# A change to a kernel

A Trainium2 kernel in raw Bass. Each change is traced through the code before it is run; then its result is given, and at the end why.

## The inputs

From the reference program:

~~~python
kernel_name = 'mk_recurrent_d1_jaxref_r8_d7aa6b'
~~~

The reference program's inputs, by name, type and shape:

~~~text
L0_attn_x: float32 [16, 512, 128]
L0_attn_conv_w: float32 [128, 1, 4]
L0_attn_conv_b: float32 [128]
L0_attn_W_r: float32 [128, 128]
L0_attn_b_r: float32 [128]
L0_attn_W_i: float32 [128, 128]
L0_attn_b_i: float32 [128]
L0_attn_log_a: float32 [128]
L0_attn_W_out: float32 [128, 128]
L0_attn_gamma: float32 [128]
L0_ffn_wqkv: float32 [2, 128, 1536]
L0_ffn_q_scale: float32 [2, 64]
L0_ffn_k_scale: float32 [2, 64]
L0_ffn_wo: float32 [2, 512, 128]
L0_ffn_ln_g: float32 [2, 128]
L0_ffn_ln_b: float32 [2, 128]
L0_ffn_w1: float32 [2, 128, 682]
L0_ffn_b1: float32 [2, 682]
L0_ffn_w2: float32 [2, 341, 128]
L0_ffn_b2: float32 [2, 128]
~~~

## The kernel

This version passes the check below.

~~~python
from contextlib import ExitStack
import numpy as np
import concourse.bass as bass
from concourse import mybir
F32 = mybir.dt.float32
BF16 = mybir.dt.bfloat16
ALU = mybir.AluOpType
ACT = mybir.ActivationFunctionType
AX = mybir.AxisListType.X
NB, L, D = 16, 512, 128
TPB = L // 128
NT = NB * TPB
DEPTH, HEADS, DH, WIN = 2, 8, 64, 64
INNER = HEADS * DH
HID = 341
CH = [(0, 128), (128, 128), (256, 85)]
LN_EPS = 1e-5
RMS_EPS = 1e-6
LN2 = 0.6931471805599453
class Queue:
    def __init__(self, sem):
        self.sem, self.items, self.count, self.seen, self.last = sem, [], 0, {}, None
    def wait(self, *toks):
        for t in toks:
            if t is not None and self.seen.get(id(t[0]), 0) < t[1]:
                self.seen[id(t[0])] = t[1]
                self.items.append(lambda e, t=t: e.wait_ge(t[0], t[1]))
    def put(self, ins):
        self.items.append(ins)
    def run(self, ins, *waits):
        self.wait(*waits)
        self.count += 1
        self.last = (self.sem, self.count)
        self.items.append(lambda e: ins(e).then_inc(self.sem, 1))
        return self.last
    def emit(self, e):
        for i in self.items:
            i(e)
class Dma:
    def __init__(self, sem):
        self.sem, self.count = sem, 0
    def start(self, q, out, in_, *waits):
        q.wait(*waits)
        self.count += 16
        q.put(lambda e: e.dma_start(out, in_).then_inc(self.sem, 16))
        return (self.sem, self.count)
def mm(out, lhsT, rhs, start=True, stop=True):
    return lambda e: e.matmul(out, lhsT, rhs, start=start, stop=stop, skip_group_check=True)
def tr(out, in_, ident):
    return lambda e: e.transpose(out, in_, ident)
def act(out, in_, f, **kw):
    return lambda e: e.activation(out, in_, f, **kw)
def tt(out, a, b, op):
    return lambda e: e.tensor_tensor(out, a, b, op)
def ts(out, a, s1, s2, op0, op1=None):
    if op1 is None:
        return lambda e: e.tensor_scalar(out, a, s1, None, op0)
    return lambda e: e.tensor_scalar(out, a, s1, s2, op0, op1)
def stt(out, a, s, b, op0, op1):
    return lambda e: e.scalar_tensor_tensor(out, a, s, b, op0, op1)
def cp(out, a):
    return lambda e: e.tensor_copy(out, a)
def zero(out, v=0.0):
    return lambda e: e.memset(out, v)
def program(nc, d, out):
    ctx = ExitStack()
    with ctx:
        def sb(name, shape, dt=F32):
            return ctx.enter_context(nc.sbuf_tensor(name, shape, dt))
        def sem(name):
            return ctx.enter_context(nc.semaphore(name))
        pe, sc, ve, po, sp = (Queue(sem(n)) for n in ("s_pe", "s_act", "s_dve", "s_pool", "s_sp"))
        X = sb("X", [128, NB * L])
        A = sb("A", [128, NB * L])
        B = sb("B", [128, NB * L])
        wqkv = sb("wqkv", [128, DEPTH, 3 * INNER])
        wo = sb("wo", [128, DEPTH, 4, 128])
        w1 = sb("w1", [128, DEPTH, 2 * HID])
        w2 = sb("w2", [128, DEPTH, 3, 128])
        wr = sb("wr", [128, 3, 128])
        tabl = sb("tabl", [128, 2, TPB, 2, DH])
        cols = sb("cols", [128, 32])
        gam = sb("gam", [128, 128])
        idf = sb("idf", [128, 128])
        idb = sb("idb", [128, 128], BF16)
        avg = sb("avg", [128, 128])
        mask = sb("mask", [128, 2, 512], BF16)
        cst = sb("cst", [128, 8])
        ab = sb("ab", [128, 16])
        st = sb("st", [128, 4, 6])
        mv = sb("mv", [128, TPB, 2])
        rst = sb("rst", [128, TPB])
        ro = sb("ro", [128, TPB])
        ss = sb("ss", [128, 16])
        rr = sb("rr", [128, 16])
        nm = sb("nm", [128, 8])
        den = sb("den", [128, 8])
        rden = sb("rden", [128, 8])
        t1 = sb("t1", [128, 1024])
        t3 = sb("t3", [128, 1024])
        t2 = sb("t2", [128, 1024])
        P = sb("P", [128, 8, 128])
        PT = sb("PT", [128, 8, 128])
        qbd = sb("qbd", [128, 8, 128])
        kT = sb("kT", [128, 4, 64 + L])
        Vn = sb("Vn", [128, TPB, INNER])
        Vs = sb("Vs", [128, TPB, INNER])
        oT = sb("oT", [128, 4, L])
        side = sb("side", [128, 3, L])
        hT = sb("hT", [128, 2, L])
        h2 = sb("h2", [128, L])
        sq = sb("sq", [128, L])
        rsd = sb("rsd", [128, L])
        ps = ctx.enter_context(nc.psum_tensor("ps", [128, 8, 512], F32))
        CB, BR, BI, LA, CW = (cols[:, i:i + 1] for i in range(5))
        cw = [cols[:, 4 + j:5 + j] for j in range(4)]
        def lcol(l, j):
            return cols[:, 8 + 9 * l + j:9 + 9 * l + j]
        one, eps_ln, eps_rms, ln2x8, mln2 = (cst[:, i:i + 1] for i in range(5))
        ld = Dma(sem("s_ld"))
        lw = Dma(sem("s_lw"))
        lt = Dma(sem("s_tab"))
        lq = Dma(sem("s_qks"))
        ring = [Dma(sem(f"s_x{i}")) for i in range(2)]
        xd = d["x"].rearrange("b (t p) d -> b p t d", p=128)
        od = out.rearrange("b (t p) d -> b p t d", p=128)
        def load_x(b, buf, *waits):
            return ring[b % 2].start(sp, buf.rearrange("p (t d) -> p t d", t=TPB), xd[b], *waits)
        xr = [side[:, 0, :], side[:, 1, :]]
        xnb = side[:, 2, :]
        xtok = {0: load_x(0, xr[0])}
        for t_, n in ((cols, "cols"), (idf, "idf")):
            small = ld.start(sp, t_[:], d[n])
        xtok[1] = load_x(1, xr[1])
        for t_, n in ((wqkv, "wqkv"), (idb, "idb"), (mask, "mask"), (avg, "avg"), (wo, "wo"),
                      (w1, "w1"), (w2, "w2"), (wr, "wr")):
            big = lw.start(sp, t_[:], d[n])
        big = lw.start(sp, gam[:], d["gamma"].partition_broadcast(128))
        for i, v in enumerate((1.0, LN_EPS, RMS_EPS, 8 * LN2, -LN2)):
            ve.run(zero(cst[:, i:i + 1], v))
        ve.run(zero(qbd[:]))
        ve.run(zero(kT[:, :, 0:64]))
        ve.run(zero(Vs[0:64, 0, :]))
        ve.run(zero(hT[64:128, :, 0:1]))
        consts = ve.run(zero(h2[64:128, 0:1]))
        def barrier():
            toks = [q.last for q in (pe, sc, ve, po) if q.last]
            for q in (pe, sc, ve, po, sp):
                q.wait(*toks)
        ATTN = "natural_log_exp_and_others"
        sc.put(lambda e: e.preload_act_table_set(ATTN))
        sc.wait(consts)
        ax, ez, u, dd, lnu, ru, half, nx, mx = (ab[:, i:i + 1] for i in range(9))
        hbr, hbi = ab[:, 9:10], ab[:, 10:11]
        k = ve.run(ts(nx, LA, -1.0, None, ALU.mult), small)
        k = ve.run(tt(ax, LA, nx, ALU.max), k)
        k = sc.run(act(ez, ax, ACT.Exp, scale=-1.0), k)
        k = ve.run(ts(u, ez, 1.0, None, ALU.add), k)
        k2 = sc.run(act(lnu, u, ACT.Ln), k)
        k = ve.run(ts(dd, u, -1.0, None, ALU.add), k)
        k = ve.run(tt(dd, ez, dd, ALU.subtract), k)
        ve.run(ts(mx, nx, 0.0, None, ALU.max))
        k = ve.run(lambda e: e.reciprocal(ru, u), k)
        k = ve.run(stt(dd, dd, ru, lnu, ALU.mult, ALU.add), k, k2)
        k = ve.run(tt(dd, dd, mx, ALU.add), k)
        decay = ve.run(ts(half, dd, -4.0, None, ALU.mult), k)
        ve.run(ts(hbr, BR, 0.5, None, ALU.mult))
        ve.run(ts(hbi, BI, 0.5, None, ALU.mult))
        ghalf = ve.run(ts(gam[:], gam[:], 0.5, None, ALU.mult), big)
        F = {}
        def ln_stats(b):
            xb = xr[b % 2].rearrange("p (t d) -> p t d", t=TPB)
            ve.wait(xtok[b])
            for t in range(TPB):
                k = ve.run(lambda e, t=t: e.bn_stats(st[:, t, :], xb[:, t, :]))
            ve.wait(k, F.get(("ln", b - 1)))
            for t in range(TPB):
                k = ve.run(lambda e, t=t: e.bn_aggr(mv[:, t, :], st[:, t, :]))
            k = sc.run(act(rst[:], mv[:, :, 1], ACT.Ln, bias=eps_ln), k, F.get(("nrm", b - 1)))
            F["ln", b] = sc.run(act(rst[:], rst[:], ACT.Exp, scale=-0.5), k)
        def ln_apply(b):
            xb = xr[b % 2].rearrange("p (t d) -> p t d", t=TPB)
            ve.wait(F["ln", b], F.get(("tx", b - 1)))
            for t in range(TPB):
                k = ve.run(ts(xnb[:, t * 128:(t + 1) * 128], xb[:, t, :], mv[:, t, 0:1], rst[:, t:t + 1],
                              ALU.subtract, ALU.mult))
            F["nrm", b] = k
            if b + 2 < NB:
                xtok[b + 2] = load_x(b + 2, xr[b % 2], k)
        def ln_turn(b, bank, *waits):
            pe.wait(F["nrm", b], small, *waits)
            for t in range(TPB):
                k = pe.run(tr(ps[:, bank, t * 128:(t + 1) * 128], xnb[:, t * 128:(t + 1) * 128], idf[:]))
            F["tx", b] = k
            F["x", b] = sc.run(act(X[:, b * L:(b + 1) * L], ps[:, bank, :], ACT.Copy), k)
            return F["x", b]
        def conv(b, part):
            x, y = X[:, b * L:(b + 1) * L], A[:, b * L:(b + 1) * L]
            if part == 0:
                k = ve.run(ts(y, x, cw[3], CB, ALU.mult, ALU.add), F["x", b])
                F["cv", b] = ve.run(stt(y[:, 1:], x[:, :L - 1], cw[2], y[:, 1:], ALU.mult, ALU.add), k)
            else:
                k = ve.run(stt(y[:, 2:], x[:, :L - 2], cw[1], y[:, 2:], ALU.mult, ALU.add), F["cv", b])
                F["cv", b] = ve.run(stt(y[:, 3:], x[:, :L - 3], cw[0], y[:, 3:], ALU.mult, ALU.add), k)
        wk = [side[:, 0, :], side[:, 1, :]]
        def rec_decay(b):
            r, w = B[:, b * L:(b + 1) * L], wk[b % 2]
            F["a", b] = sc.run(act(r, r, ACT.Exp, scale=half, bias=half), decay)
            F["a2", b] = po.run(tt(w, r, r, ALU.mult), F["a", b], F.get(("in", b - 2)), F.get(("sum", b - 2)))
        def rec_root(b):
            w = wk[b % 2]
            k = ve.run(ts(w, w, 1.0, -1.0, ALU.min, ALU.mult), F["a2", b])
            k = sc.run(act(w, w, ACT.Ln, bias=one), k)
            F["rt", b] = sc.run(act(w, w, ACT.Exp, scale=0.5, bias=mln2), k)
        def rec_input(b):
            a = A[:, b * L:(b + 1) * L]
            F["in", b] = po.run(tt(a, a, wk[b % 2], ALU.mult), F["rt", b])
        def rec_scan(b):
            a, r = A[:, b * L:(b + 1) * L], B[:, b * L:(b + 1) * L]
            F["hs", b] = ve.run(lambda e: e.tensor_tensor_scan(a, r, a, 0.0, ALU.mult, ALU.add), F["in", b])
        def rec_out(b, bank, *waits):
            a = A[:, b * L:(b + 1) * L]
            pe.wait(F["hs", b], *waits)
            for t in range(TPB):
                k = pe.run(mm(ps[:, bank, t * 128:(t + 1) * 128], a[:, t * 128:(t + 1) * 128], wr[:, 2, :]))
            F["out", b] = sc.run(act(a, ps[:, bank, :], ACT.Copy), k)
            return F["out", b]
        def rec_square(b):
            F["sqo", b] = sc.run(act(xnb, A[:, b * L:(b + 1) * L], ACT.Square), F["out", b], F.get(("sum", b - 1)))
        def rec_sum(b):
            k = ve.run(lambda e: e.tensor_reduce(ro[:], xnb.rearrange("p (t d) -> p t d", t=TPB), AX, ALU.add),
                       F["sqo", b], F.get(("s", b - 1)))
            F["sum", b] = k
            k = sc.run(act(ro[:], ro[:], ACT.Ln, scale=1.0 / D, bias=eps_rms), k)
            F["rms", b] = sc.run(act(ro[:], ro[:], ACT.Exp, scale=-0.5), k)
        def rec_scale(b):
            ve.wait(F["rms", b], ghalf)
            for t in range(TPB):
                a = A[:, b * L + t * 128:b * L + (t + 1) * 128]
                F["s", b] = ve.run(stt(a, a, ro[:, t:t + 1], gam[:], ALU.mult, ALU.mult))
        ln_stats(0)
        ln_apply(0)
        ln_turn(0, 7)
        vs_lo = [Dma(sem(f"s_vl{t}")) for t in range(TPB)]
        vs_hi = [Dma(sem(f"s_vh{t}")) for t in range(TPB)]
        for l in range(DEPTH):
            if l:
                sc.put(lambda e: e.preload_act_table_set(ATTN))
            qv = t2[:, 0:256].rearrange("p (i s e) -> p i s e", i=2, s=2)
            tb = lt.start(sp, tabl[:], d["tab"])
            for i, n in enumerate(("q_scale", "k_scale")):
                lq.start(sp, qv[:, i, 0, :], d[n][l].partition_broadcast(128))
                lq.start(sp, qv[:, i, 1, 0:32], d[n][l, 32:64].partition_broadcast(128))
                qt = lq.start(sp, qv[:, i, 1, 32:64], d[n][l, 0:32].partition_broadcast(128))
            for i in range(2):
                for s in range(2):
                    k = ve.run(tt(tabl[:, i, :, s, :], tabl[:, i, :, s, :],
                                  qv[:, i, s, :].unsqueeze(1).to_broadcast([128, TPB, DH]), ALU.mult), qt, tb)
            tabk = k
            T = {}
            tq = [t1, t3]
            def vbank(i):
                return 2 if i % 2 else 7
            def obank(i):
                return vbank(i + 4)
            def shift_in(b):
                x = X[:, b * L:(b + 1) * L]
                h = hT[:, b % 2, :]
                free = T.get(("vm", 4 * b - 5))
                ve.run(cp(h[0:64, :], x[0:64, :]), free, F["x", b])
                T["h", b] = ve.run(cp(h[64:128, 1:L], x[64:128, 0:L - 1]))
            def turn_qk(i):
                c0 = tq[i % 2][:]
                pe.wait(T["tn", i], T.get(("PT", i - 1)))
                for bank in (5, 6):
                    for c in range(4):
                        m = 4 * (bank - 5) + c
                        k = pe.run(tr(ps[:, bank, c * 128:(c + 1) * 128], c0[:, m * 128:(m + 1) * 128], idf[:]))
                    T["tp", i, bank] = k
                T["tqk", i] = k
            def keep_qk(i):
                t = i % TPB
                src = ps[:, 5, :].rearrange("p (g q) -> p g q", q=64)
                sc.run(act(qbd[0:64, :, 0:64], src[0:64], ACT.Copy), T["tp", i, 5], T.get(("sim", i - 1)))
                T["qk", i] = sc.run(act(qbd[64:128, :, 64:128], src[64:128], ACT.Copy))
                T["kt", i] = ve.run(cp(kT[:, :, 64 + t * 128:64 + (t + 1) * 128],
                                       ps[:, 6, :].rearrange("p (c q) -> p c q", c=4)), T["tp", i, 6],
                                    T.get(("sim", i - 1)))
            def qk_proj(i):
                b, t = divmod(i, TPB)
                h = hT[:, b % 2, t * 128:(t + 1) * 128]
                pe.wait(T["h", b], T.get(("t2", i - 1)), big)
                for n in range(2):
                    k = pe.run(mm(ps[:, n, :], h, wqkv[:, l, n * 512:(n + 1) * 512]))
                T["qkv", i] = k
            def square(i):
                s2 = t2[:].rearrange("p (h e) -> p h e", e=DH)
                s16 = ps[:, 0:2, :].rearrange("p i (h e) -> p (i h) e", e=DH)
                k = sc.run(act(s2, s16, ACT.Square), T["qkv", i], T.get(("add", i - 1)), tabk)
                k = ve.run(lambda e: e.tensor_reduce(ss[:], s2, AX, ALU.add), k, T.get(("rr", i - 1)))
                T["ss", i] = ve.run(ts(ss[:], ss[:], 1e-24, None, ALU.max), k)
            def rotate(i):
                t = i % TPB
                r1 = tq[i % 2]
                qk = ps[:, 0:2, :].rearrange("p i (h e) -> p i h e", e=DH)
                o1 = r1[:].rearrange("p (i h e) -> p i h e", i=2, e=DH)
                o2 = t2[:].rearrange("p (i h e) -> p i h e", i=2, e=DH)
                C = tabl[:, :, t, 0, :].unsqueeze(2).to_broadcast([128, 2, HEADS, DH])
                S = tabl[:, :, t, 1, :]
                ve.run(tt(o1, qk, C, ALU.mult), tabk, T.get(("tqk", i - 2)))
                for s in range(2):
                    k = ve.run(tt(o2[:, :, :, 32 * s:32 * s + 32], qk[:, :, :, 32 - 32 * s:64 - 32 * s],
                                  S[:, :, 32 * s:32 * s + 32].unsqueeze(2).to_broadcast([128, 2, HEADS, 32]), ALU.mult))
                T["t2", i] = k
                T["add", i] = po.run(tt(r1[:], r1[:], t2[:], ALU.add), k)
            def v_proj(i):
                b, t = divmod(i, TPB)
                h = hT[:, b % 2, t * 128:(t + 1) * 128]
                pe.wait(T["h", b], T.get(("v", i - 1)), T.get(("o", i - 4)))
                T["vm", i] = pe.run(mm(ps[:, vbank(i), :], h, wqkv[:, l, 1024:1536]))
            def keep_v(i):
                t = i % TPB
                T["v", i] = sc.run(act(Vn[:, t, :], ps[:, vbank(i), :], ACT.Copy), T["vm", i], T.get(("av", i - 4)),
                                   T.get(("vs", i - 4)), T.get(("vslo", i - 3)))
                shift_v(i)
            def shift_v(i):
                t = i % TPB
                if t > 0:
                    T["vslo", i] = vs_lo[t].start(sp, Vs[0:64, t, :], Vn[64:128, t - 1, :], T["v", i], T.get(("av", i - 4)))
                T["vs", i] = vs_hi[t].start(sp, Vs[64:128, t, :], Vn[0:64, t, :], T["v", i], T.get(("av", i - 4)))
            def norm_rt(i):
                k = sc.run(act(rr[:], ss[:], ACT.Ln, scale=65536.0), T["ss", i], T.get(("tn", i - 1)))
                T["rr", i] = sc.run(act(rr[:], rr[:], ACT.Exp, scale=-0.5, bias=ln2x8), k)
            def scale_qk(i):
                v = tq[i % 2][:].rearrange("p (h e) -> p h e", e=DH)
                T["tn", i] = po.run(tt(v, v, rr[:].unsqueeze(2).to_broadcast([128, 16, DH]), ALU.mult),
                                    T["add", i], T["rr", i])
            def turn_p(i):
                pe.wait(T["pn", i], T.get(("qk", i + 1)), T.get(("kt", i + 1)))
                for g in range(8):
                    k = pe.run(tr(ps[:, 5 + g // 4, (g % 4) * 128:(g % 4 + 1) * 128], P[:, g, :], idf[:]))
                T["tp2", i] = k
            def keep_p(i):
                T["PT", i] = sc.run(act(PT[:], ps[:, 5:7, :].rearrange("p s (g q) -> p (s g) q", g=4), ACT.Copy),
                                    T["tp2", i], T.get(("av", i - 1)))
            def sims(i):
                t = i % TPB
                pe.wait(T["qk", i], T["kt", i], T.get(("e", i - 1)))
                for s in range(2):
                    pe.put(mm(ps[:, 3 + s, :], idb[:], mask[:, min(t, 1), :], True, False))
                    for c in (2 * s, 2 * s + 1):
                        for w in range(2):
                            g = 2 * c + w
                            k0 = t * 128 + w * 64
                            k = pe.run(mm(ps[:, 3 + s, (g % 4) * 128:(g % 4 + 1) * 128], qbd[:, g, :],
                                          kT[:, c, k0:k0 + 128], False, True))
                T["sim", i] = k
            def row_max(i):
                S8 = ps[:, 3:5, :].rearrange("p s (g k) -> p (s g) k", g=4)
                T["nm", i] = ve.run(lambda e: e.tensor_reduce(nm[:], S8, AX, ALU.max, negate=True),
                                    T["sim", i], T.get(("e", i - 1)))
            def exps(i):
                sc.wait(T["nm", i], T.get(("tp2", i - 1)), T.get(("pn", i - 1)))
                for g in range(8):
                    k = sc.run(act(P[:, g, :], ps[:, 3 + g // 4, (g % 4) * 128:(g % 4 + 1) * 128], ACT.Exp,
                                   bias=nm[:, g:g + 1], accum_out=den[:, g:g + 1]))
                T["e", i] = k
            def normalise(i):
                k = ve.run(lambda e: e.reciprocal(rden[:], den[:]), T["e", i])
                T["pn", i] = ve.run(tt(P[:], P[:], rden[:].unsqueeze(2).to_broadcast([128, 8, 128]), ALU.mult), k)
            def attend(i):
                b, t = divmod(i, TPB)
                pe.wait(T["PT", i], T["v", i], T["vs", i], T.get(("vslo", i)), T.get(("o", i - 1)), T.get(("v", i + 2)), T.get("misc"))
                for c in range(4):
                    for w in range(2):
                        for hh in range(2):
                            V = Vn if w else Vs
                            h = 2 * c + hh
                            k = pe.run(mm(ps[64 * hh:64 * hh + 64, obank(i), c * 128 + w * 64:c * 128 + w * 64 + 64],
                                          V[:, t, h * DH:(h + 1) * DH], PT[:, 2 * c + w, 64 * hh:64 * hh + 64]))
                T["av", i] = k
            def keep_o(i):
                b, t = divmod(i, TPB)
                T["o", i] = sc.run(act(oT[:, :, t * 128:(t + 1) * 128],
                                       ps[:, obank(i), :].rearrange("p (c q) -> p c q", c=4), ACT.Copy),
                                   T["av", i], T.get(("wo", b - 1)))
            def proj(b, z):
                pe.wait(T["o", 4 * b + 3], T.get(("v", min(z + 2, NT - 1))))
                for c in range(4):
                    k = pe.run(mm(ps[:, obank(z), :], wo[:, l, c, :], oT[:, c, :], c == 0, c == 3))
                T["wo", b] = k
                x = X[:, b * L:(b + 1) * L]
                k = ve.run(tt(x, ps[:, obank(z), :], x, ALU.add), k)
                T["misc"] = k
                ve.run(cp(h2[0:64, :], x[0:64, :]), k, T.get(("hn", b - 1)))
                T["h2", b] = ve.run(cp(h2[64:128, 1:L], x[64:128, 0:L - 1]))
            def mean(b, z):
                k = pe.run(mm(ps[:, obank(z), :], avg[:], h2[:]), T["h2", b], T.get(("v", min(z + 2, NT - 1))),
                           T.get(("o", min(z - 2, NT - 1))))
                T["misc"] = T["hc", b] = ve.run(tt(sq[:], h2[:], ps[:, obank(z), :], ALU.subtract), k, T.get(("hn", b - 1)))
                T["sq", b] = sc.run(act(rsd[:], sq[:], ACT.Square), T["hc", b], T.get(("hn", b - 1)))
            def var(b, z):
                l9 = lcol(l, 0), lcol(l, 1)
                k = pe.run(mm(ps[:, obank(z), :], avg[:], rsd[:]), T["sq", b], T.get(("v", min(z + 2, NT - 1))),
                           T.get(("o", min(z - 2, NT - 1))), T["misc"])
                k = sc.run(act(rsd[:], ps[:, obank(z), :], ACT.Ln, bias=eps_ln), k)
                T["misc"] = k
                k = sc.run(act(rsd[:], rsd[:], ACT.Exp, scale=-0.5), k)
                hn = B[:, b * L:(b + 1) * L]
                k = ve.run(tt(hn, sq[:], rsd[:], ALU.mult), k)
                T["hn", b] = ve.run(ts(hn, hn, l9[0], l9[1], ALU.mult, ALU.add), k)
            def side_work(l, i):
                def at(f, first, *args):
                    b, r = divmod(i - first, 4)
                    if r == 0 and 0 <= b < NB:
                        f(b, *args)
                if l == 0:
                    at(conv, 0, 0)
                    at(conv, 1, 1)
                    if i % 4 < 2 and i // 4 + 1 < NB:
                        (ln_stats, ln_apply)[i % 4](i // 4 + 1)
                else:
                    at(rec_decay, 0)
                    at(rec_root, 1)
                    at(rec_input, 2)
                    at(rec_scan, 3)
                    at(rec_square, 7)
                    at(rec_sum, 8)
                    at(rec_scale, 9)
            shift_in(0)
            for i in range(NT + 9):
                j, n = i - 2, i - 3
                if 0 <= j < NT:
                    turn_qk(j)
                    keep_qk(j)
                if 0 <= n < NT:
                    normalise(n)
                if 0 <= i - 1 < NT:
                    keep_v(i - 1)
                if 0 <= n - 1 < NT:
                    keep_o(n - 1)
                if i < NT:
                    qk_proj(i)
                    square(i)
                    norm_rt(i)
                    if i % TPB == 3 and i // TPB + 1 < NB:
                        shift_in(i // TPB + 1)
                if i >= 7 and (i - 7) % 4 == 0 and (i - 7) // 4 < NB:
                    proj((i - 7) // 4, n)
                if i >= 8 and (i - 8) % 4 == 0 and (i - 8) // 4 < NB:
                    mean((i - 8) // 4, n)
                if i >= 9 and (i - 9) % 4 == 0 and (i - 9) // 4 < NB:
                    var((i - 9) // 4, n)
                if i % 4 == 2:
                    b = i // 4 + 1 if l == 0 else i // 4 - 1
                    if 0 <= b < NB:
                        T["misc"] = (ln_turn if l == 0 else rec_out)(
                            b, obank(n), T.get(("v", min(i - 1, NT - 1))), T.get(("o", min(n - 2, NT - 1))), T.get("misc"))
                if 0 <= j < NT:
                    sims(j)
                    row_max(j)
                if i < NT:
                    rotate(i)
                    scale_qk(i)
                side_work(l, i)
                if 0 <= n < NT:
                    turn_p(n)
                    keep_p(n)
                if 0 <= j < NT:
                    exps(j)
                if i < NT:
                    v_proj(i)
                if 0 <= n < NT:
                    attend(n)
            barrier()
            gl = [t1[:, 0:512], t1[:, 512:1024], t2[:, 0:512]]
            hh = [P[:].rearrange("p g q -> p (g q)"), PT[:].rearrange("p g q -> p (g q)")]
            hx = [[hh[0][:, 0:512], hh[0][:, 512:1024], t2[:, 512:1024]],
                  [hh[1][:, 0:512], hh[1][:, 512:1024], rsd[:]]]
            ti = [t3[:, 0:512], t3[:, 512:1024]]
            U = {}
            def up(b):
                hn = B[:, b * L:(b + 1) * L]
                for j, (o, n) in enumerate(CH):
                    kg = pe.run(mm(ps[0:n, 3 + j, :], w1[:, l, HID + o:HID + o + n], hn), U.get(("g", j)))
                    ka = pe.run(mm(ps[0:n, j, :], w1[:, l, o:o + n], hn), U.get(("a", j)))
                    U["g", j] = sc.run(act(gl[j][0:n, :], ps[0:n, 3 + j, :], ACT.Gelu, bias=lcol(l, 6 + j)[0:n, :]),
                                       kg, U.get(("a", j)))
                    U["a", j] = ve.run(stt(hx[b % 2][j][0:n, :], ps[0:n, j, :], lcol(l, 3 + j)[0:n, :],
                                           gl[j][0:n, :], ALU.add, ALU.mult), ka, U["g", j], U.get(("y", b - 2)))
                U["h", b] = U["a", 2]
                U["hn", b] = ka
            def down(b):
                pe.wait(U["h", b], U.get(("x", b - 1)))
                for j, (o, n) in enumerate(CH):
                    k = pe.run(mm(ps[:, 6, :], w2[0:n, l, j, :], hx[b % 2][j][0:n, :], j == 0, j == 2))
                U["y", b] = k
                x = X[:, b * L:(b + 1) * L]
                F["x", b] = U["x", b] = ve.run(stt(x, ps[:, 6, :], lcol(l, 2), x, ALU.add, ALU.add), k)
            def gates(b):
                xc, r = A[:, b * L:(b + 1) * L], B[:, b * L:(b + 1) * L]
                k = pe.run(mm(ps[:, 7, :], wr[:, 0, :], xc), F["cv", b], U.get(("ti", b - 1)), big)
                F["r", b] = k = sc.run(act(r, ps[:, 7, :], ACT.Tanh, scale=0.5, bias=hbr), k, U["hn", b])
                U["gr"] = k
            def gates2(b):
                xc = A[:, b * L:(b + 1) * L]
                k = pe.run(mm(ps[:, 7, :], wr[:, 1, :], xc), U["gr"])
                U["ti", b] = k = sc.run(act(ti[b % 2], ps[:, 7, :], ACT.Tanh, scale=0.5, bias=hbi), k, U.get(("xi", b - 2)))
                U["xi", b] = ve.run(stt(xc, ti[b % 2], 1.0, xc, ALU.add, ALU.mult), k)
            xe = [oT[:, 0, :], oT[:, 1, :]]
            ge = [oT[:, 2, :], oT[:, 3, :]]
            def end_turn(b):
                x = X[:, b * L:(b + 1) * L]
                pe.wait(U["x", b], U.get(("sy", b - 1)))
                for t in range(TPB):
                    k = pe.run(tr(ps[:, 7, t * 128:(t + 1) * 128], x[:, t * 128:(t + 1) * 128], idf[:]))
                U["th", b] = sc.run(act(ge[b % 2], ps[:, 7, :], ACT.Tanh, scale=0.5), k, U.get(("st", b - 2)))
            def end_out(b):
                g = ge[b % 2]
                k = ve.run(stt(g, g, 1.0, ps[:, 7, :], ALU.add, ALU.mult), U["th", b])
                U["sy", b] = k
                k = ve.run(tt(g, g, A[:, b * L:(b + 1) * L], ALU.mult), k, F["s", b])
                k = ve.run(tt(g, g, xe[b % 2], ALU.add), k, xtok[b])
                U["st", b] = st_out[b % 2].start(sp, od[b], g.rearrange("p (t d) -> p t d", t=TPB), k)
                if b + 2 < NB:
                    xtok[b + 2] = load_x(b + 2, xe[b % 2], k)
            if l:
                st_out = [Dma(sem(f"s_o{i}")) for i in range(2)]
                for b in range(2):
                    xtok[b] = load_x(b, xe[b])
            for b in range(NB + 3):
                if b < NB:
                    up(b)
                if 0 <= b - 1 < NB:
                    if l == 0:
                        gates(b - 1)
                    down(b - 1)
                    if l == 0:
                        gates2(b - 1)
                if l and 0 <= b - 2 < NB:
                    end_turn(b - 2)
                    end_out(b - 2)
            barrier()
        last = {i: U["st", NB - 2 + i] for i in range(2)}
        sp.wait(*last.values())
        block = ctx.enter_context(nc.Block())
        @block.tensor
        def _(e):
            pe.emit(e)
        @block.scalar
        def _(e):
            sc.emit(e)
        @block.vector
        def _(e):
            ve.emit(e)
        @block.gpsimd
        def _(e):
            po.emit(e)
        @block.sync
        def _(e):
            sp.emit(e)
def constants():
    f = np.float32
    half = np.arange(0, DH, 2, dtype=f)
    inv = (f(1.0) / np.power(f(10000.0), half / f(DH), dtype=f)).astype(f)
    t = np.arange(L, dtype=f)
    fr = (t[:, None] * inv[None, :]).astype(f)
    fr = np.concatenate([fr, fr], -1).astype(np.float64)
    base = (half + f(0.4 * DH)) / f(1.4 * DH)
    power = (t - f(L // 2)) / f(WIN // 2)
    scale = np.power(base[None, :].astype(np.float64), power[:, None].astype(np.float64))
    scale = np.concatenate([scale, scale], -1)
    cos, sin = np.cos(fr), np.sin(fr)
    sgn = np.concatenate([-np.ones(32), np.ones(32)])[None, :]
    tab = np.stack([np.stack([8 * cos * scale, 8 * sin * scale * sgn], 1),
                    np.stack([cos / scale, sin / scale * sgn], 1)], 0)
    tab = tab.reshape(2, TPB, 128, 2, DH).transpose(2, 0, 1, 3, 4).astype(f)
    q = np.arange(64)[:, None]
    k = np.arange(128)[None, :]
    ok = (k >= q) & (k <= q + 64)
    first = ok & (k >= 64)
    mask = np.zeros((2, 2, 64, 2, 2, 128), f)
    for v in range(2):
        for w in range(2):
            good = first if (v == 0 and w == 0) else ok
            mask[v, :, :, :, w, :] = np.where(good, 0.0, -1e30)[None, :, None, :]
    mask = mask.reshape(2, 128, 512).transpose(1, 0, 2)
    eye = np.eye(128, dtype=f)
    return tab, mask, eye
def kernel(**inputs):
    import ml_dtypes
    import concourse.bacc as bacc
    from concourse.bass_utils import run_bass_kernel_spmd as run
    a = {n.split("_", 2)[2]: np.ascontiguousarray(v) for n, v in inputs.items()}
    tab, mask, eye = constants()
    cols = np.zeros((128, 32), np.float32)
    cols[:, 0], cols[:, 1], cols[:, 2], cols[:, 3] = a["conv_b"], a["b_r"], a["b_i"], a["log_a"]
    cols[:, 4:8] = a["conv_w"][:, 0, :]
    w2 = np.zeros((128, DEPTH, 3, 128), np.float32)
    for l in range(DEPTH):
        c = cols[:, 8 + 9 * l:17 + 9 * l]
        c[:, 0], c[:, 1], c[:, 2] = a["ln_g"][l], a["ln_b"][l], a["b2"][l]
        for j, (o, n) in enumerate(CH):
            c[:n, 3 + j] = a["b1"][l, o:o + n]
            c[:n, 6 + j] = a["b1"][l, HID + o:HID + o + n]
            w2[:n, l, j, :] = a["w2"][l, o:o + n, :]
    feed = {
        "x": a["x"], "cols": cols, "idf": eye, "idb": eye.astype(ml_dtypes.bfloat16),
        "mask": mask.astype(ml_dtypes.bfloat16), "avg": np.full((128, 128), 1.0 / D, np.float32), "tab": tab,
        "wr": np.stack([a["W_r"].T, a["W_i"].T, a["W_out"].T], 1),
        "wqkv": a["wqkv"].transpose(1, 0, 2), "w1": a["w1"].transpose(1, 0, 2), "w2": w2,
        "wo": a["wo"].reshape(DEPTH, 4, 128, 128).transpose(2, 0, 1, 3),
        "gamma": a["gamma"], "q_scale": a["q_scale"], "k_scale": a["k_scale"],
    }
    feed = {n: np.ascontiguousarray(v) for n, v in feed.items()}
    nc = bacc.Bacc("TRN2", target_bir_lowering=False, num_devices=1)
    d = {n: nc.dram_tensor(f"in_{n}", v.shape, mybir.dt.from_np(v.dtype), kind="ExternalInput").ap() for n, v in feed.items()}
    out = nc.dram_tensor("out_0", (NB, L, D), F32, kind="ExternalOutput").ap()
    program(nc, d, out)
    r = run(nc, [{f"in_{n}": v for n, v in feed.items()}], core_ids=[0])
    return r.results[0]["out_0"]
~~~

## The check

Each version is built for the chip and then run in the instruction-level simulator with its race detector on. The run must end, and the outputs must be finite and agree with the reference within bounds. A version can fail by a data race, a semaphore race, a deadlock, NaN or inf, wrong values, a read of memory that it has not written, or a refusal by the build. The simulator fills memory that was never written with NaN and refuses most reads of bytes that still belong to an earlier tile.

## Change 1, to the kernel above

~~~diff
--- before.py
+++ after.py
@@ -173,10 +173,12 @@
             ve.wait(xtok[b])
             for t in range(TPB):
                 k = ve.run(lambda e, t=t: e.bn_stats(st[:, t, :], xb[:, t, :]))
-            ve.wait(k, F.get(("ln", b - 1)))
+            ve.wait(k, F.get(("ln", b - 1)), F.get(("nrm", b - 1)))
             for t in range(TPB):
                 k = ve.run(lambda e, t=t: e.bn_aggr(mv[:, t, :], st[:, t, :]))
-            k = sc.run(act(rst[:], mv[:, :, 1], ACT.Ln, bias=eps_ln), k, F.get(("nrm", b - 1)))
+            F["st", b] = k
+        def ln_root(b):
+            k = sc.run(act(rst[:], mv[:, :, 1], ACT.Ln, bias=eps_ln), F["st", b], F.get(("nrm", b - 1)))
             F["ln", b] = sc.run(act(rst[:], rst[:], ACT.Exp, scale=-0.5), k)
         def ln_apply(b):
             xb = xr[b % 2].rearrange("p (t d) -> p t d", t=TPB)
@@ -192,7 +194,9 @@
             for t in range(TPB):
                 k = pe.run(tr(ps[:, bank, t * 128:(t + 1) * 128], xnb[:, t * 128:(t + 1) * 128], idf[:]))
             F["tx", b] = k
-            F["x", b] = sc.run(act(X[:, b * L:(b + 1) * L], ps[:, bank, :], ACT.Copy), k)
+            F["lnbank", b] = bank
+        def ln_keep(b):
+            F["x", b] = sc.run(act(X[:, b * L:(b + 1) * L], ps[:, F["lnbank", b], :], ACT.Copy), F["tx", b])
             return F["x", b]
         def conv(b, part):
             x, y = X[:, b * L:(b + 1) * L], A[:, b * L:(b + 1) * L]
@@ -206,11 +210,15 @@
         def rec_decay(b):
             r, w = B[:, b * L:(b + 1) * L], wk[b % 2]
             F["a", b] = sc.run(act(r, r, ACT.Exp, scale=half, bias=half), decay)
+        def rec_a2(b):
+            r, w = B[:, b * L:(b + 1) * L], wk[b % 2]
             F["a2", b] = po.run(tt(w, r, r, ALU.mult), F["a", b], F.get(("in", b - 2)), F.get(("sum", b - 2)))
         def rec_root(b):
             w = wk[b % 2]
-            k = ve.run(ts(w, w, 1.0, -1.0, ALU.min, ALU.mult), F["a2", b])
-            k = sc.run(act(w, w, ACT.Ln, bias=one), k)
+            F["a2n", b] = ve.run(ts(w, w, 1.0, -1.0, ALU.min, ALU.mult), F["a2", b])
+        def rec_root2(b):
+            w = wk[b % 2]
+            k = sc.run(act(w, w, ACT.Ln, bias=one), F["a2n", b])
             F["rt", b] = sc.run(act(w, w, ACT.Exp, scale=0.5, bias=mln2), k)
         def rec_input(b):
             a = A[:, b * L:(b + 1) * L]
@@ -223,7 +231,9 @@
             pe.wait(F["hs", b], *waits)
             for t in range(TPB):
                 k = pe.run(mm(ps[:, bank, t * 128:(t + 1) * 128], a[:, t * 128:(t + 1) * 128], wr[:, 2, :]))
-            F["out", b] = sc.run(act(a, ps[:, bank, :], ACT.Copy), k)
+            F["mmo", b], F["obank", b] = k, bank
+        def rec_keep(b):
+            F["out", b] = sc.run(act(A[:, b * L:(b + 1) * L], ps[:, F["obank", b], :], ACT.Copy), F["mmo", b])
             return F["out", b]
         def rec_square(b):
             F["sqo", b] = sc.run(act(xnb, A[:, b * L:(b + 1) * L], ACT.Square), F["out", b], F.get(("sum", b - 1)))
@@ -231,7 +241,8 @@
             k = ve.run(lambda e: e.tensor_reduce(ro[:], xnb.rearrange("p (t d) -> p t d", t=TPB), AX, ALU.add),
                        F["sqo", b], F.get(("s", b - 1)))
             F["sum", b] = k
-            k = sc.run(act(ro[:], ro[:], ACT.Ln, scale=1.0 / D, bias=eps_rms), k)
+        def rec_rms(b):
+            k = sc.run(act(ro[:], ro[:], ACT.Ln, scale=1.0 / D, bias=eps_rms), F["sum", b])
             F["rms", b] = sc.run(act(ro[:], ro[:], ACT.Exp, scale=-0.5), k)
         def rec_scale(b):
             ve.wait(F["rms", b], ghalf)
@@ -239,8 +250,12 @@
                 a = A[:, b * L + t * 128:b * L + (t + 1) * 128]
                 F["s", b] = ve.run(stt(a, a, ro[:, t:t + 1], gam[:], ALU.mult, ALU.mult))
         ln_stats(0)
+        ln_root(0)
         ln_apply(0)
         ln_turn(0, 7)
+        ln_keep(0)
+        ln_stats(1)
+        ln_root(1)
         vs_lo = [Dma(sem(f"s_vl{t}")) for t in range(TPB)]
         vs_hi = [Dma(sem(f"s_vh{t}")) for t in range(TPB)]
         for l in range(DEPTH):
@@ -271,18 +286,19 @@
                 T["h", b] = ve.run(cp(h[64:128, 1:L], x[64:128, 0:L - 1]))
             def turn_qk(i):
                 c0 = tq[i % 2][:]
-                pe.wait(T["tn", i], T.get(("PT", i - 1)))
+                pe.wait(T["tn", i], T.get(("PT", i - 2)))
                 for bank in (5, 6):
                     for c in range(4):
                         m = 4 * (bank - 5) + c
                         k = pe.run(tr(ps[:, bank, c * 128:(c + 1) * 128], c0[:, m * 128:(m + 1) * 128], idf[:]))
                     T["tp", i, bank] = k
                 T["tqk", i] = k
-            def keep_qk(i):
-                t = i % TPB
+            def keep_q(i):
                 src = ps[:, 5, :].rearrange("p (g q) -> p g q", q=64)
                 sc.run(act(qbd[0:64, :, 0:64], src[0:64], ACT.Copy), T["tp", i, 5], T.get(("sim", i - 1)))
                 T["qk", i] = sc.run(act(qbd[64:128, :, 64:128], src[64:128], ACT.Copy))
+            def keep_k(i):
+                t = i % TPB
                 T["kt", i] = ve.run(cp(kT[:, :, 64 + t * 128:64 + (t + 1) * 128],
                                        ps[:, 6, :].rearrange("p (c q) -> p c q", c=4)), T["tp", i, 6],
                                     T.get(("sim", i - 1)))
@@ -296,23 +312,30 @@
             def square(i):
                 s2 = t2[:].rearrange("p (h e) -> p h e", e=DH)
                 s16 = ps[:, 0:2, :].rearrange("p i (h e) -> p (i h) e", e=DH)
-                k = sc.run(act(s2, s16, ACT.Square), T["qkv", i], T.get(("add", i - 1)), tabk)
-                k = ve.run(lambda e: e.tensor_reduce(ss[:], s2, AX, ALU.add), k, T.get(("rr", i - 1)))
+                T["s2", i] = sc.run(act(s2, s16, ACT.Square), T["qkv", i], T.get(("add", i - 1)), tabk)
+            def norm_sum(i):
+                s2 = t2[:].rearrange("p (h e) -> p h e", e=DH)
+                k = ve.run(lambda e: e.tensor_reduce(ss[:], s2, AX, ALU.add), T["s2", i], T.get(("rr", i - 1)))
                 T["ss", i] = ve.run(ts(ss[:], ss[:], 1e-24, None, ALU.max), k)
-            def rotate(i):
+            def rotate(i, part):
                 t = i % TPB
                 r1 = tq[i % 2]
                 qk = ps[:, 0:2, :].rearrange("p i (h e) -> p i h e", e=DH)
                 o1 = r1[:].rearrange("p (i h e) -> p i h e", i=2, e=DH)
                 o2 = t2[:].rearrange("p (i h e) -> p i h e", i=2, e=DH)
-                C = tabl[:, :, t, 0, :].unsqueeze(2).to_broadcast([128, 2, HEADS, DH])
+                if part == 0:
+                    C = tabl[:, :, t, 0, :].unsqueeze(2).to_broadcast([128, 2, HEADS, DH])
+                    ve.run(tt(o1, qk, C, ALU.mult), T["s2", i], T.get(("tqk", i - 2)))
+                    return
                 S = tabl[:, :, t, 1, :]
-                ve.run(tt(o1, qk, C, ALU.mult), tabk, T.get(("tqk", i - 2)))
                 for s in range(2):
                     k = ve.run(tt(o2[:, :, :, 32 * s:32 * s + 32], qk[:, :, :, 32 - 32 * s:64 - 32 * s],
-                                  S[:, :, 32 * s:32 * s + 32].unsqueeze(2).to_broadcast([128, 2, HEADS, 32]), ALU.mult))
+                                  S[:, :, 32 * s:32 * s + 32].unsqueeze(2).to_broadcast([128, 2, HEADS, 32]), ALU.mult),
+                               T["ss", i])
                 T["t2", i] = k
-                T["add", i] = po.run(tt(r1[:], r1[:], t2[:], ALU.add), k)
+            def add_qk(i):
+                r1 = tq[i % 2]
+                T["add", i] = po.run(tt(r1[:], r1[:], t2[:], ALU.add), T["t2", i])
             def v_proj(i):
                 b, t = divmod(i, TPB)
                 h = hT[:, b % 2, t * 128:(t + 1) * 128]
@@ -345,8 +368,9 @@
                                     T["tp2", i], T.get(("av", i - 1)))
             def sims(i):
                 t = i % TPB
-                pe.wait(T["qk", i], T["kt", i], T.get(("e", i - 1)))
+                pe.wait(T["qk", i], T["kt", i])
                 for s in range(2):
+                    pe.wait(T.get(("e", i - 1, s)))
                     pe.put(mm(ps[:, 3 + s, :], idb[:], mask[:, min(t, 1), :], True, False))
                     for c in (2 * s, 2 * s + 1):
                         for w in range(2):
@@ -354,20 +378,24 @@
                             k0 = t * 128 + w * 64
                             k = pe.run(mm(ps[:, 3 + s, (g % 4) * 128:(g % 4 + 1) * 128], qbd[:, g, :],
                                           kT[:, c, k0:k0 + 128], False, True))
+                    T["sim", i, s] = k
                 T["sim", i] = k
-            def row_max(i):
-                S8 = ps[:, 3:5, :].rearrange("p s (g k) -> p (s g) k", g=4)
-                T["nm", i] = ve.run(lambda e: e.tensor_reduce(nm[:], S8, AX, ALU.max, negate=True),
-                                    T["sim", i], T.get(("e", i - 1)))
+            def row_max(i, s):
+                S4 = ps[:, 3 + s, :].rearrange("p (g k) -> p g k", g=4)
+                T["nm", i, s] = ve.run(lambda e: e.tensor_reduce(nm[:, 4 * s:4 * s + 4], S4, AX, ALU.max, negate=True),
+                                       T["sim", i, s], T.get(("e", i - 1, s)))
             def exps(i):
-                sc.wait(T["nm", i], T.get(("tp2", i - 1)), T.get(("pn", i - 1)))
-                for g in range(8):
-                    k = sc.run(act(P[:, g, :], ps[:, 3 + g // 4, (g % 4) * 128:(g % 4 + 1) * 128], ACT.Exp,
-                                   bias=nm[:, g:g + 1], accum_out=den[:, g:g + 1]))
-                T["e", i] = k
+                sc.wait(T.get(("tp2", i - 1)), T.get(("rd", i - 1)))
+                for s in range(2):
+                    sc.wait(T["nm", i, s])
+                    for g in range(4 * s, 4 * s + 4):
+                        k = sc.run(act(P[:, g, :], ps[:, 3 + s, (g % 4) * 128:(g % 4 + 1) * 128], ACT.Exp,
+                                       bias=nm[:, g:g + 1], accum_out=den[:, g:g + 1]))
+                    T["e", i, s] = k
+            def invert(i):
+                T["rd", i] = ve.run(lambda e: e.reciprocal(rden[:], den[:]), T["e", i, 1], T.get(("pn", i - 1)))
             def normalise(i):
-                k = ve.run(lambda e: e.reciprocal(rden[:], den[:]), T["e", i])
-                T["pn", i] = ve.run(tt(P[:], P[:], rden[:].unsqueeze(2).to_broadcast([128, 8, 128]), ALU.mult), k)
+                T["pn", i] = po.run(tt(P[:], P[:], rden[:].unsqueeze(2).to_broadcast([128, 8, 128]), ALU.mult), T["rd", i])
             def attend(i):
                 b, t = divmod(i, TPB)
                 pe.wait(T["PT", i], T["v", i], T["vs", i], T.get(("vslo", i)), T.get(("o", i - 1)), T.get(("v", i + 2)), T.get("misc"))
@@ -385,93 +413,118 @@
                                        ps[:, obank(i), :].rearrange("p (c q) -> p c q", c=4), ACT.Copy),
                                    T["av", i], T.get(("wo", b - 1)))
             def proj(b, z):
-                pe.wait(T["o", 4 * b + 3], T.get(("v", min(z + 2, NT - 1))))
+                pe.wait(T["o", 4 * b + 3], T.get(("v", min(z + 2, NT - 1))), T.get(("o", min(z - 2, NT - 1))))
                 for c in range(4):
                     k = pe.run(mm(ps[:, obank(z), :], wo[:, l, c, :], oT[:, c, :], c == 0, c == 3))
                 T["wo", b] = k
+            def proj_add(b, z):
                 x = X[:, b * L:(b + 1) * L]
-                k = ve.run(tt(x, ps[:, obank(z), :], x, ALU.add), k)
-                T["misc"] = k
-                ve.run(cp(h2[0:64, :], x[0:64, :]), k, T.get(("hn", b - 1)))
+                T["misc"] = T["xa", b] = ve.run(tt(x, ps[:, obank(z), :], x, ALU.add), T["wo", b], F["cv", b])
+            def shift_h2(b):
+                x = X[:, b * L:(b + 1) * L]
+                ve.run(cp(h2[0:64, :], x[0:64, :]), T["xa", b], T.get(("hc", b - 1)))
                 T["h2", b] = ve.run(cp(h2[64:128, 1:L], x[64:128, 0:L - 1]))
             def mean(b, z):
-                k = pe.run(mm(ps[:, obank(z), :], avg[:], h2[:]), T["h2", b], T.get(("v", min(z + 2, NT - 1))),
-                           T.get(("o", min(z - 2, NT - 1))))
-                T["misc"] = T["hc", b] = ve.run(tt(sq[:], h2[:], ps[:, obank(z), :], ALU.subtract), k, T.get(("hn", b - 1)))
+                T["mu", b] = pe.run(mm(ps[:, obank(z), :], avg[:], h2[:]), T["h2", b], T.get(("v", min(z + 2, NT - 1))),
+                                    T.get(("o", min(z - 2, NT - 1))))
+            def centre(b, z):
+                T["misc"] = T["hc", b] = ve.run(tt(sq[:], h2[:], ps[:, obank(z), :], ALU.subtract), T["mu", b])
+            def square_hc(b):
                 T["sq", b] = sc.run(act(rsd[:], sq[:], ACT.Square), T["hc", b], T.get(("hn", b - 1)))
             def var(b, z):
-                l9 = lcol(l, 0), lcol(l, 1)
-                k = pe.run(mm(ps[:, obank(z), :], avg[:], rsd[:]), T["sq", b], T.get(("v", min(z + 2, NT - 1))),
-                           T.get(("o", min(z - 2, NT - 1))), T["misc"])
-                k = sc.run(act(rsd[:], ps[:, obank(z), :], ACT.Ln, bias=eps_ln), k)
+                T["va", b] = pe.run(mm(ps[:, obank(z), :], avg[:], rsd[:]), T["sq", b], T.get(("v", min(z + 2, NT - 1))),
+                                    T.get(("o", min(z - 2, NT - 1))))
+            def root_var(b, z):
+                k = sc.run(act(rsd[:], ps[:, obank(z), :], ACT.Ln, bias=eps_ln), T["va", b])
                 T["misc"] = k
-                k = sc.run(act(rsd[:], rsd[:], ACT.Exp, scale=-0.5), k)
+                T["rs", b] = sc.run(act(rsd[:], rsd[:], ACT.Exp, scale=-0.5), k)
+            def scale_hc(b):
                 hn = B[:, b * L:(b + 1) * L]
-                k = ve.run(tt(hn, sq[:], rsd[:], ALU.mult), k)
-                T["hn", b] = ve.run(ts(hn, hn, l9[0], l9[1], ALU.mult, ALU.add), k)
-            def side_work(l, i):
+                k = ve.run(tt(hn, sq[:], rsd[:], ALU.mult), T["rs", b], F.get(("hs", b)))
+                T["hn", b] = ve.run(ts(hn, hn, lcol(l, 0), lcol(l, 1), ALU.mult, ALU.add), k)
+            shift_in(0)
+            for i in range(NT + 8):
+                j, n = i - 2, i - 3
                 def at(f, first, *args):
                     b, r = divmod(i - first, 4)
                     if r == 0 and 0 <= b < NB:
                         f(b, *args)
-                if l == 0:
-                    at(conv, 0, 0)
-                    at(conv, 1, 1)
-                    if i % 4 < 2 and i // 4 + 1 < NB:
-                        (ln_stats, ln_apply)[i % 4](i // 4 + 1)
-                else:
-                    at(rec_decay, 0)
-                    at(rec_root, 1)
-                    at(rec_input, 2)
-                    at(rec_scan, 3)
-                    at(rec_square, 7)
-                    at(rec_sum, 8)
-                    at(rec_scale, 9)
-            shift_in(0)
-            for i in range(NT + 9):
-                j, n = i - 2, i - 3
+                def turn_misc(b, z):
+                    w = T.get(("v", min(z + 2, NT - 1))), T.get(("o", min(z - 2, NT - 1)))
+                    if l == 0:
+                        ln_turn(b, obank(z), *w)
+                    else:
+                        rec_out(b, obank(z), *w)
+                def keep_misc(b):
+                    T["misc"] = (ln_keep if l == 0 else rec_keep)(b)
+                ti0 = -3 if l == 0 else 5
+                if i < NT:
+                    qk_proj(i)
                 if 0 <= j < NT:
                     turn_qk(j)
-                    keep_qk(j)
+                if 0 <= n < NT:
+                    invert(n)
+                if i < NT:
+                    square(i)
+                    rotate(i, 0)
+                if 0 <= j < NT:
+                    keep_q(j)
+                    keep_k(j)
                 if 0 <= n < NT:
                     normalise(n)
                 if 0 <= i - 1 < NT:
-                    keep_v(i - 1)
-                if 0 <= n - 1 < NT:
-                    keep_o(n - 1)
+                    scale_qk(i - 1)
                 if i < NT:
-                    qk_proj(i)
-                    square(i)
-                    norm_rt(i)
-                    if i % TPB == 3 and i // TPB + 1 < NB:
-                        shift_in(i // TPB + 1)
-                if i >= 7 and (i - 7) % 4 == 0 and (i - 7) // 4 < NB:
-                    proj((i - 7) // 4, n)
-                if i >= 8 and (i - 8) % 4 == 0 and (i - 8) // 4 < NB:
-                    mean((i - 8) // 4, n)
-                if i >= 9 and (i - 9) % 4 == 0 and (i - 9) // 4 < NB:
-                    var((i - 9) // 4, n)
-                if i % 4 == 2:
-                    b = i // 4 + 1 if l == 0 else i // 4 - 1
-                    if 0 <= b < NB:
-                        T["misc"] = (ln_turn if l == 0 else rec_out)(
-                            b, obank(n), T.get(("v", min(i - 1, NT - 1))), T.get(("o", min(n - 2, NT - 1))), T.get("misc"))
-                if 0 <= j < NT:
-                    sims(j)
-                    row_max(j)
-                if i < NT:
-                    rotate(i)
-                    scale_qk(i)
-                side_work(l, i)
+                    v_proj(i)
+                    keep_v(i)
+                at(proj, 7, n)
+                at(mean, 8, n)
+                at(turn_misc, ti0, n)
+                at(var, 10, n)
+                at(keep_misc, ti0)
+                at(square_hc, 9)
+                at(root_var, 10, n)
+                if l == 0:
+                    at(ln_root, -5)
+                else:
+                    at(rec_decay, 0)
+                    at(rec_root2, 3)
+                    at(rec_square, 8)
+                    at(rec_rms, 10)
+                    at(rec_a2, 0)
+                    at(rec_input, 3)
                 if 0 <= n < NT:
                     turn_p(n)
                     keep_p(n)
+                if i < NT:
+                    norm_sum(i)
+                    rotate(i, 1)
+                    add_qk(i)
+                    norm_rt(i)
+                at(proj_add, 7, n)
+                at(centre, 8, n)
                 if 0 <= j < NT:
+                    sims(j)
+                    row_max(j, 0)
+                    row_max(j, 1)
                     exps(j)
-                if i < NT:
-                    v_proj(i)
                 if 0 <= n < NT:
                     attend(n)
+                    keep_o(n)
+                at(shift_h2, 7)
+                at(scale_hc, 11)
+                if l == 0:
+                    at(ln_apply, -4)
+                    at(conv, 1, 0)
+                    at(conv, 4, 1)
+                    at(ln_stats, -6)
+                else:
+                    at(rec_root, 1)
+                    at(rec_scan, 4)
+                    at(rec_sum, 9)
+                    at(rec_scale, 10)
+                if i % 4 == 2 and i // 4 + 1 < NB:
+                    shift_in(i // 4 + 1)
             barrier()
             gl = [t1[:, 0:512], t1[:, 512:1024], t2[:, 0:512]]
             hh = [P[:].rearrange("p g q -> p (g q)"), PT[:].rearrange("p g q -> p (g q)")]
~~~

### Trace

Step 1. Hunks in order.
- `ln_stats` splits: new `ln_root` (ACT, `mv`→`rst`); the wait on `nrm` moves to `bn_aggr`.
- `ln_turn` loses its ACT copy to `ln_keep`, which reads the recorded bank.
- `rec_decay`, `rec_root`, `rec_out`, `rec_sum` split into `rec_a2`, `rec_root2`, `rec_keep`, `rec_rms`.
- Before the loops: `ln_root(0)`, `ln_keep(0)`, `ln_stats(1)`, `ln_root(1)`.
- `turn_qk` waits on `PT` of i-2 (banks 5, 6); `keep_qk` splits.
- `square`/`rotate` split into `norm_sum`, two rotate parts, `add_qk` (banks 0, 1, `t2`, `t1`/`t3`).
- `sims`, `row_max`, `exps` work by half (banks 3, 4); `normalise` moves to GpSimd, with `invert` on Vector.
- `proj`, `mean`, `var` split into PE and reader parts (banks 2, 7).
- The loop is reordered: `v_proj(i)`, `keep_v(i)` early, `keep_o(n)` at the end, trip count NT+8 = 72.

Step 2. Deadlock? Every wait takes a token from a Python dict, so it names an instruction already listed earlier. The listing is one total order that all queues follow, so no cycle can form. Direct lookups need their keys: `F["st", b]`, `T["s2", i]`, `T["e", i, 1]`, `T["rd", i]`, `F["cv", b]` (conv part 1 at trip 4b+4, `proj_add` at 4b+7) are all set before use. Where `.get` gives None, however, there is no order at all, and those places need care.

Step 3. Banks 0 and 1. `qk_proj(i)` waits on `T["t2", i-1]`, the last Vector read; `rotate(i, 0)` waits on `T["s2", i]`, so ScalarE has left the banks before VectorE enters. `t2` is rewritten by `square(i)` after `add(i-1)`. `tq[i % 2]` is rewritten after `tqk(i-2)`, listed in the same trip by `turn_qk(j)`, which itself waited on `tn`. These places are ordered.

Step 4. Banks 5 and 6. Trip i lists `turn_qk(j)`, then `turn_p(j-1)`. Trip i-1 ended its use with `keep_p(j-2)`, exactly the `PT` of i-2 now waited on. `turn_p(n)` waits on `qk(n+1)` and `kt(n+1)`, both listed above it in that trip.

Step 5. Softmax. `exps(j)` waits on `tp2(j-1)` and `rd(j-1)`, so `P` and `den` are free. `invert(n)` waits on `e(n,1)`, ScalarE's last, and on `pn(n-1)` for `rden`. GpSimd's multiply reads only `P` and `rden`, both SBUF, so PSUM is not touched. `sims` waits per half on `e(i-1, s)` before the mask matmul, which starts bank 3+s. Each of these closes by a named token.

Step 6. Values and V shifts. `keep_v(i)` waits on `av(i-4)`, listed in trip i-1, on `vs(i-4)` and on `vslo(i-3)`. `Vn` and `Vs` are not overwritten early. `hT`: `shift_in(b)` in trip 4b-2 waits on `vm(4b-5)`, and `F["x", b]` comes from trip 4b-3.

Step 7. Banks 2 and 7 in a middle trip, i = 9, n = 6. `v_proj(9)` uses `vbank(9)` = 2; the side matmul uses `obank(6)` = `vbank(10)` = 7, after `v(8)` and `o(4)`. `attend(6)` then waits on `T.get("misc")`, the reader of that side result, and writes bank 7; `keep_o(6)` reads it. `v_proj(10)` in trip 10 writes bank 7 after `T.get(("o", i - 4))` = `o(6)`. So the side reader is ordered before `v_proj(10)` only through `attend` and `keep_o`.

Step 8. What if a side use falls in a trip with n < 0, where there is no `attend`? `ti0 = -3` for layer 0: `at(turn_misc, ti0, n)` gives divmod(1+3, 4) = (1, 0), so b = 1 fires in trip i = 1, n = -2. `obank(-2)` = `vbank(2)` = 7. `ln_turn(1, 7)` writes bank 7 after `v(0)`; `ln_keep(1)` has ScalarE read all of bank 7 into X and sets `misc`. The guard `if 0 <= n < NT` skips `attend(-2)`, so nobody on PE waits on that `misc`.

Step 9. The next writer of bank 7 is `v_proj(2)` in trip 2: `pe.wait(T["h", b], T.get(("v", i - 1)), T.get(("o", i - 4)))`. `h(0)` is old, `o(-2)` is None. `v(1)` is a ScalarE count, but `keep_v(1)` is listed in trip 1 before `at(keep_misc, ti0)`, so its count is lower than that of `ln_keep(1)`. Reaching `v(1)` says nothing about the copy.

Step 10. Could another PE wait before `v_proj(2)` order it? `qk_proj(2)` waits on `t2(1)`: Vector's `rotate(1,1)` follows `norm_sum(1)`, which waits on `s2(1)` and `rr(0)`. `square(1)` precedes `ln_keep(1)` on ScalarE, and `rr(0)` belongs to trip 0. `turn_qk(0)` in trip 2 waits on `tn(0)`, that is `add(0)` and `rr(0)`, again trip 0. `turn_p`, `sims` and `attend` do not run in trip 1. `norm_rt(1)` is after `ln_keep(1)` on ScalarE, but its token reaches PE only through `tn(1)`, in trip 3. No path exists.

Step 11. In the earlier order `keep_v(i - 1)` sat in the following trip, so the ScalarE count of `v(i-1)` covered the side copy made before it; listing `keep_v(i)` ahead removed that cover. PE's write and ScalarE's read of bank 7 are thus unordered. The Trainium skill's PSUM page says such an access by two engines to one bank and quadrant is not arbitrated and must be guarded by semaphores.

Step 12. Remaining places. Layer 1 starts its side use in trip 5, n = 2, so `attend` covers it. In the tail, `var(15)` in trip 70 reuses bank 2 after `sq(15)`, which waits on `hc(15)`; `scale_hc(15)` is in trip 71, the last. `h2` is rewritten after `hc(b-1)`, `sq` after `scale_hc(b-1)`, whose second instruction waits on the one that reads `sq`, `ro` after `s(b-1)`. All these hold.

Step 13. The one fault found is the missing order between `ln_keep(1)` and `v_proj(2)` on bank 7, in the first trips of layer 0. In likely timing the copy ends first, so values might survive, but nothing orders the pair, and a race detector is expected to report it. The forecast is a data race.

Verdict before the run: it fails with a data race (chance of passing: 9 in 100).

### Result

The version failed with a data race.

~~~text
PsumBankConflict: PSUM bank conflict (core 0): PE WRITE(ps) and the earlier Activation READ(ps) both use PSUM bank 7, partitions 0-31, and nothing orders them: the earlier instruction is Activation instruction #14 and engine PE is only synchronized with Activation instructions through #13.
Prior Instruction I-7970 : ACT Activation wait:S[s_pe]>=14 out=[dt.float32@X_set+512:[[8192, 128], [1, 512]]] in=[dt.float32@ps_set+3584:[[4096, 128], [1, 512]], 0, 1, 0] func=ActivationFunctionType.Copy  update:S[s_act]++1
Current Instruction I-86 :  PE Matmult wait:S[s_act]>=13 out=[dt.float32@ps_set+3584:[[4096, 128], [1, 512]]] in=[dt.float32@wqkv_set+1024:[[3072, 128], [1, 512]], dt.float32@hT_set+256:[[1024, 128], [1, 128]]] start_tensor_calc=True stop_tensor_calc=True tile_size=(128, 128) tile_position=(0, 0)  update:S[s_pe]++1
~~~

## Trying a fix

Steps 8 to 10 found this fault. The message's Activation instruction #14 is `ln_keep(1)` reading bank 7, PE is synchronized only through #13, `keep_v(1)`, and I-86 is `v_proj(2)`. A repair can make that PE write wait for the side reader even where no `attend` runs; `v_proj` is the next writer.

~~~diff
--- before.py
+++ after.py
@@ -340,5 +340,5 @@
                 b, t = divmod(i, TPB)
                 h = hT[:, b % 2, t * 128:(t + 1) * 128]
-                pe.wait(T["h", b], T.get(("v", i - 1)), T.get(("o", i - 4)))
+                pe.wait(T["h", b], T.get(("v", i - 1)), T.get(("o", i - 4)), T.get("misc"))
                 T["vm", i] = pe.run(mm(ps[:, vbank(i), :], h, wqkv[:, l, 1024:1536]))
             def keep_v(i):
~~~

In trip 2 `T["misc"]` is the token of `ln_keep(1)`, so PE waits for count 14 before `v_proj(2)` writes bank 7. In later trips the token again belongs to an instruction listed before, so no cycle can arise, and `attend` mostly covers it already. No buffer grows. The remaining risk is a second unordered pair in the reordered loop; the tail trips and the handovers of banks 0 to 6 look ordered. Chance of passing: 90 in 100.

The patched version passed the check.

The run confirms that the build, the race detector and the values are clean with the added wait; nothing was run on a chip. The patch cures the fault. From trip 4 on, `o(i - 4)` already implies the wait, because `attend(i - 4)` took the same `misc`, so only the unsafe overlap of the first trips is given up. The listing shows no other place to mend, and no hunk was tested alone.

## Why change 1 failed

The deciding rule is that two engines may not use one PSUM bank and quadrant unordered. It is in both the message and the Trainium skill's PSUM page, which says the hardware does not arbitrate.

In the first kernel `ln_turn(1)` ran in trip 2 on bank 2, and the next writer, `v_proj(3)`, waited on `v(2)`, a ScalarE instruction listed after that copy. An overlap on a chip would raise an error and spoil data; whether these two overlap there is not run.

The trace in hindsight. Steps 8 to 10 decided it, and the message's two counts confirm them. Some side claims are false or loose.

Step 1, "the wait on `nrm` moves to `bn_aggr`": it is added there, and `ln_root` keeps it too.

Step 2, "Every wait takes a token from a Python dict": some tokens are plain variables, such as `k`, `small` and `tabk`; each still names an instruction listed earlier. "There is no order at all" where `.get` gives None is too strong: that argument adds no wait, but queue order or another wait may still order the pair.

Step 6, "`F["x", b]` comes from trip 4b-3": this holds for layer 0 and b of at least 1. `F["x", 0]` is set before the loops, and in layer 1 the token comes from `down(b)` of layer 0.

Step 7, "only through `attend` and `keep_o`": `turn_qk(8)` in trip 10 also waits on `PT(6)`, whose `keep_p(6)` follows the side copy on ScalarE.

Step 8, "nobody on PE waits on that `misc`": this is loose, since `attend(0)` in trip 3 passes that same token to `pe.wait`, too late; in the failing version `Queue.wait` drops it there, because `sims(0)` has already made PE wait on a later ScalarE count.

Step 10, "reaches PE only through `tn(1)`, in trip 3": `sims(0)` in trip 2 waits on `qk(0)`, a ScalarE instruction listed after `norm_rt(1)`: `keep_q(0)` is in trip 2 and `norm_rt(1)` in trip 1, so that wait already covers it, though it comes after `v_proj(2)`.

The failing run settles the missing path, and the patched version passes with that path added.

To carry over. When a PSUM evacuation is moved earlier on its queue, recount which other reads its completion token used to cover, above all in the first trips, where `.get` returns None and guarded stages do not run.
